# A change to a kernel

A Trainium2 kernel in raw Bass. Each change is traced through the code before it is run; then its result is given, and at the end why.

## The inputs

From the reference program:

~~~python
kernel_name = 'mk_perceiver_d1_seqx_r2_7542b3'
~~~

The reference program's inputs, by name, type and shape:

~~~text
x: float32 [2, 512, 512]
ctx_1024: float32 [2, 8192, 512]
L0_xattn_w_q: float32 [512, 512]
L0_xattn_w_kv: float32 [512, 64]
L0_xattn_w_concat: float32 [512, 512]
L0_attn_w_qkv: float32 [512, 1536]
L0_attn_b_qkv: float32 [1536]
L0_attn_w_proj: float32 [512, 512]
L0_attn_b_proj: float32 [512]
L0_ffn_gate_w: float32 [512, 8]
L0_ffn_Wu: float32 [8, 512, 128]
L0_ffn_Wv: float32 [8, 512, 128]
L0_ffn_Wo: float32 [8, 128, 512]
~~~

## The kernel

This version passes the check below. Parts that the changes do not touch are left out, as marked.

~~~python
from contextlib import ExitStack
import concourse.bass as bass
from concourse import mybir
ALU = mybir.AluOpType
ACT = mybir.ActivationFunctionType
F32 = mybir.dt.float32
F32R = mybir.dt.float32r
F16 = mybir.dt.float16
BF16 = mybir.dt.bfloat16
I32 = mybir.dt.int32
AX = mybir.AxisListType.X
P = 128
N_BANK = 512
DH = 32
SHIFT_UNIT = 64.0
EPS_LN = 1e-5
EPS_Z = 1e-8
EXPONENT_BITS = 0x7F800000
GAP_LIMIT = 60.0
def perceiver_block(nc, x, ctx_in, w_q, w_kv, w_concat, w_qkv, b_qkv, w_proj, b_proj, gate_w, w_u, w_v, w_o, out):
    B, L, D = x.shape
    M = ctx_in.shape[1]
    H = D // DH
    E, _, R = w_u.shape
    DC = D // P
    LT = L // P
    TT = B * LT
    NG = B * M // N_BANK
    GB = NG // B
    KT = M // P
    UNITS = B * H
    STEPS = KT // 2
    NP = 8
    LEAD = 5
    SCALE = float(DH) ** -0.5
    CONSTS = 2 + 4 + 9 + E
    OC = 2 * DH + 1
    with ExitStack() as stack:
        def sb(name, shape, dt=F32):
            return stack.enter_context(nc.sbuf_tensor(name, shape, dt))
        def sem(name):
            return stack.enter_context(nc.semaphore(name))
        psum = stack.enter_context(nc.psum_tensor("psum", [P, 8, N_BANK], F32))
        resid = sb("resid", [P, TT, D])
        wkv_hi = sb("wkv_hi", [P, DC, 4 * DH], F32R)
        with ExitStack() as same:
            wkv_sb = same.enter_context(nc.sbuf_tensor("wkv_sb", [P, DC, 4, DH], F32))
# ... lines 48 to 74 left out
        with ExitStack() as same:
            arena = same.enter_context(nc.sbuf_tensor("arena", [P, 176 * 256 + 64], F32))
        def parts_of_arena(prefix, blocks, holder):
            made, at = {}, 0
            for kib, size in list(blocks.items()) + [(176.25, 0)]:
                if kib > at:
                    holder.enter_context(nc.sbuf_tensor("%s_gap%d" % (prefix, at), [P, int((kib - at) * 256)], F32))
                if size:
                    made[kib] = holder.enter_context(nc.sbuf_tensor("%s_%d" % (prefix, kib), [P, size * 256], F32R))
                at = kib + size
            return made
# ... lines 86 to 89 left out
        def region(kib, shape, dt=F32):
            n = 1
            for s in shape:
                n *= s
            size = 4 if dt == F32 else 2
            a = arena[:, int(kib * 256):int(kib * 256) + n * size // 4]
            if size == 2:
                a = a.bitcast(dt)
            names = "abcd"[:len(shape)]
            if len(shape) == 1:
                return a
            return a.rearrange("p (%s) -> p %s" % (" ".join(names), " ".join(names)), **dict(zip(names, shape)))
        featT = region(160.25, [DC, TT * P])
        def chunks(part, n):
            return part[:].rearrange("p (a n) -> p a n", a=n)
# ... lines 105 to 122 left out
        heads = region(64, [TT, D])
        qlo = region(120.25, [2 * DC, N_BANK], F16)
        wc_sb = region(146, [DC, D])
        qpos = region(160.25, [DC, N_BANK])
        qneg = region(168.25, [DC, N_BANK])
        box_hi = [region(128.25, [DC, N_BANK], F16), region(144.25, [DC, N_BANK], F16)]
        box_lo = [region(132.25, [DC, N_BANK], F16), region(148.25, [DC, N_BANK], F16)]
        wqkv_sb = [region(8 * i, [DC, D]) for i in range(3)]
        wqkv_lo = [chunks(late_parts[8 * i], DC) for i in range(3)]
        wqkv_hi = [chunks(late_parts[32 + 8 * i], DC) for i in range(3)]
        wproj_sb = region(24, [DC, D])
        wproj_lo = chunks(late_parts[24], DC)
        wproj_hi = chunks(late_parts[72], DC)
        feat_hi = chunks(late_parts[160.25], DC)
        feat_lo = chunks(late_parts[56], DC)
        wu_at, wv_at, wo_at = (0, 8), (32, 40), (16, 48)
        def experts_of(part):
            return part[:].rearrange("p (e c r) -> p e c r", e=E // 2, c=DC)
        wu_sb, wv_sb = ([region(k, [E // 2, DC, R]) for k in at] for at in (wu_at, wv_at))
        wu_lo, wv_lo = ([experts_of(late_parts[k]) for k in at] for at in (wu_at, wv_at))
        wu_hi, wv_hi = ([experts_of(late_parts[k]) for k in at] for at in ((80, 88), (96, 104)))
        wo_sb = [region(k, [E // 2, D]) for k in wo_at]
        wo_lo = [chunks(late_parts[k], E // 2) for k in wo_at]
        wo_hi = [chunks(late_parts[k], E // 2) for k in (112, 120)]
        xn2 = region(144, [TT, D])
        qf = region(80, [DC, B * L])
        kf = region(96, [TT, D])
        vf = region(112, [TT, DC, P + 1])
        bias_kv = region(129, [2 * D])
        state = region(133, [B * DC, P + 4])
        ela = region(138, [2, N_BANK])
        elb = region(142, [1, N_BANK])
        la = region(144, [TT, D])
        bproj_sb = sb("bproj_sb", [P, D])
        bq_sb = sb("bq_sb", [P, DC])
        gate_sb = sb("gate_sb", [P, DC, E])
        gate_hi = sb("gate_hi", [P, DC, E], F32R)
        gate_lo = sb("gate_lo", [P, DC, E], F32R)
        lg_rows = region(145, [B, N_BANK])
        lg = sb("lg", [P, TT, E])
        gate = sb("gate", [P, TT, E])
        gmax = sb("gmax", [P, TT])
        gsum = sb("gsum", [P, TT])
        ge = sb("ge", [P, TT, E])
        cmpa = region(24, [TT * E, E])
        cmpb = region(26, [TT * E, E])
        lower = sb("lower", [P, E, E])
        rank = sb("rank", [P, TT, E])
        zden = sb("zden", [P, 2, 2, 4])
        ffe = region(137, [2, N_BANK])
        fft = region(141, [2, N_BANK])
        ffs = late_parts[128][:].rearrange("p (h s n) -> p h s n", h=2, s=2)
        ffs_hi, ffs_lo = ffs[:, 0], ffs[:, 1]
        names = """x_loaded0 x_loaded1 wq_loaded wkv_loaded ctx_loaded0 ctx_loaded1 ctx_loaded2 ctx_loaded3 consts_ready
            dve_link act_link bn_done std_done xn_ready xT_tp xT_copied q_mm q_copied
            ctx_tp ctxT_copied ctxT_split wkv_split ext_ready key_hi unit_rows kv_mm kv_copied stat_done kparts_ready v_scaled q_ready qparts_loaded0 qparts_loaded1 wc_loaded v_tp v_hi v_copied
            max_scores max_read shift_cols shift_tp shift_ready shift_loaded shift_final q_hi qpos_ready qneg_ready box_mm box_hi_ready box_ready box_read box_loaded gap_ready gap_count flag_ready
            scores_ready exp_done lo_ready prob_slot_free out_slot_free heads_ready sums_done
            late_loaded concat_tp concat_copied concat_mm concat_added ffnw_loaded bias_loaded
            qkv_q qkv_qexp qkv_qdone qkv_k qkv_kb qkv_kexp qkv_kdone qkv_v qkv_vdone state_mm state_done
            la_mm la_done la_tp la_copied proj_mm proj_added
            xT_split wq_high wq_split wqkv_high wqkv_split wproj_high wproj_split ffnw_high ffnw_split la_split
            gate_high gate_split logit_rows logit_rows_copied logit_tp logit_read logit_done gate_exp gate_done ffn_u ffn_v ffn_sigmoid ffn_s ffn_s_hi ffn_s_split ffn_y ffn_added out_done""".split()
        s = {n: sem(n) for n in names}
        wq_loaded, wkv_loaded, consts_ready = (s[n] for n in ("wq_loaded", "wkv_loaded", "consts_ready"))
        ctx_loaded = [s[f"ctx_loaded{i}"] for i in range(4)]
        x_dram = x.rearrange("b (t p) d -> p (b t) d", p=P)
        out_dram = out.rearrange("b (t p) d -> p (b t) d", p=P)
        ctx_dram = ctx_in.rearrange("b m d -> (b m) d").rearrange("(g t p) d -> g p t d", p=P, t=4)
        block = stack.enter_context(nc.Block())
        @block.sync
        def _(sp):
            def load(dst, src, signal):
                return sp.dma_start(dst, src).then_inc(signal, 16)
            for b in range(B):
                load(resid[:, b * LT:(b + 1) * LT], x_dram[:, b * LT:(b + 1) * LT], s[f"x_loaded{b}"])
            load(wq_sb, w_q.rearrange("(c p) n -> p c n", p=P), wq_loaded)
            for c in range(4):
                load(ctx_ring[:, c], ctx_dram[c], ctx_loaded[c])
                if c == 0:
                    for i in range(4):
                        lo = 0 if i < 3 else DH
                        load(wkv_sb[:, :, i, :], w_kv.rearrange("(c p) n -> p c n", p=P)[:, :, lo:lo + DH], wkv_loaded)
            with sp.Fori(1, NG // 4) as i:
                for c in range(4):
                    sp.wait_ge(s["ctx_tp"], i * 8 + (2 * c - 6))
                    load(ctx_ring[:, c], ctx_dram[bass.ds(4 * i + c, 1)].rearrange("g p t d -> p (g t) d"), ctx_loaded[c])
            qv = qparts.rearrange("p (c j) l -> p c j l", j=4)
            sp.wait_ge(s["v_tp"], KT // 16)
            sp.wait_ge(s["kparts_ready"], 1)
            for b in range(B):
                sp.wait_ge(s["q_ready"], b + 1)
                cs = slice(b * DC, (b + 1) * DC)
                for j in range(4):
                    rows = slice(DH * j, DH * (j + 1))
                    load(qv[0:DH, cs, j, :], qhi[rows, cs, :], s[f"qparts_loaded{b}"])
                    load(qv[DH:2 * DH, cs, j, :], qhi[rows, cs, :], s[f"qparts_loaded{b}"])
                    load(qv[2 * DH:3 * DH, cs, j, :], qlo[rows, cs, :], s[f"qparts_loaded{b}"])
            for b in range(B):
                sp.wait_ge(s["box_ready"], b + 1)
                for c in range(DC):
                    load(qv[3 * DH:3 * DH + 1, b * DC + c], box_hi[b][0:4, c], s["box_loaded"])
                    load(qv[3 * DH + 1:3 * DH + 2, b * DC + c], box_lo[b][0:4, c], s["box_loaded"])
            sp.wait_ge(s["box_loaded"], 32 * B * DC)
            sp.wait_ge(s["flag_ready"], 1)
            with sp.If(sp.value_load(go_general[0:1, 0:1], min_val=0, max_val=1) > 0):
                sp.wait_ge(s["shift_ready"], 2)
# ... lines 230 to 236 left out
            load(wc_sb, w_concat.rearrange("(c p) n -> p c n", p=P), s["wc_loaded"])
            load(bproj_sb[:], b_proj.rearrange("(a n) -> a n", a=1).broadcast_to([P, D]), s["bias_loaded"])
            sp.dma_start(bq_sb[:], b_qkv[0:D].rearrange("(c p) -> p c", p=P), allow_slow_non_contiguous=True)\
                .then_inc(s["bias_loaded"], 16)
            load(gate_sb[:], gate_w.rearrange("(c p) e -> p c e", p=P), s["bias_loaded"])
# ... lines 242 to 255 left out
            for t in range(TT):
                sp.wait_ge(s["ffn_added"], (E - 1) * TT + t + 1)
                load(out_dram[:, t], resid[:, t], s["out_done"])
            sp.wait_ge(s["out_done"], 16 * TT)
        @block.gpsimd
        def _(pool):
            done = [0]
            def step(ins):
                done[0] += 1
                ins.then_inc(consts_ready, 1)
                pool.wait_ge(consts_ready, done[0])
# ... lines 267 to 285 left out
        def _(act):
            def layernorm_std(k):
                act.wait_ge(s["bn_done"], k + 1)
                nc.scalar.activation(std[:], mv[:, :, 1], ACT.Sqrt).then_inc(s["std_done"], 1)
# ... lines 290 to 299 left out
            def copy_context(c, group):
                for half in range(2):
                    act.wait_ge(s["ctx_tp"], group * 2 + (half + 1))
                    if half == 0:
                        act.wait_ge(s["kv_mm"], group + 1)
                    nc.scalar.copy(ctxT_hi[:, c % 2, 2 * half:2 * half + 2, :],
                                   psum[:, 2 * half:2 * half + 2, :]).then_inc(s["ctxT_copied"], 1)
            def copy_keys(c, group):
                act.wait_ge(s["kv_mm"], group + 3)
                nc.scalar.activation(kvT[:, bass.ds(group * N_BANK, N_BANK)], psum[:, 4 + c % 2, :], ACT.Copy,
                                     accum_out=kstat[:, 2, bass.ds(group, 1)]).then_inc(s["kv_copied"], 1)
            def some(start, size):
                return slice(start, start + size) if isinstance(start, int) else bass.ds(start, size)
            def scale_keys(b, start, size):
                keys = some(start, size)
                nc.scalar.activation(kparts[0:3 * DH, keys], kvT[0:3 * DH, keys], ACT.Copy,
                                     scale=kinv[0:3 * DH, b:b + 1]).then_inc(s["key_hi"], 1)
            def scale_values(i, j):
                keys = slice((4 * i + j) * N_BANK, (4 * i + j + 1) * N_BANK) if isinstance(i, int) else \
                    bass.ds(i * (4 * N_BANK) + j * N_BANK, N_BANK)
                turn = slice(i, i + 1) if isinstance(i, int) else bass.ds(i, 1)
                nc.scalar.activation(vT[0][DH * j:DH * (j + 1), turn].rearrange("p i n -> p (i n)"), kvT[3 * DH:4 * DH, keys],
                                     ACT.Copy, scale=kinv[3 * DH:4 * DH, 0:1]).then_inc(s["v_scaled"], 1)
# ... lines 323 to 346 left out
            def queries_above(b):
                if b:
                    act.wait_ge(s["box_mm"], b * DC)
                nc.scalar.activation(qpos, qT[:, b * DC:(b + 1) * DC], ACT.Relu, scale=qpow[:, b:b + 1])\
                    .then_inc(s["qpos_ready"], 1)
            def queries_high(b):
                cs = slice(b * DC, (b + 1) * DC)
                nc.scalar.activation(qhi[:, cs], qT[:, cs], ACT.Copy, scale=qpow[:, b:b + 1]).then_inc(s["q_hi"], 1)
            def values_high(i):
                act.wait_ge(s["v_tp"], i + 1)
                nc.scalar.copy(v_sb[:, 16 * i:16 * (i + 1), 0:DH].rearrange("p (j t) d -> p j t d", j=4),
                               psum[:, (i + 4) % 8, :].rearrange("p (t j d) -> p j t d", t=4, j=4)).then_inc(s["v_hi"], 1)
            def bound_high(b):
                act.wait_ge(s["box_mm"], (b + 1) * DC)
                if b:
                    act.wait_ge(s["q_ready"], 1)
                nc.scalar.copy(box_hi[b][0:4], psum[0:4, b * DC:(b + 1) * DC, :]).then_inc(s["box_hi_ready"], 1)
# ... lines 364 to 376 left out
                nc.scalar.activation(vT[1][DH * j:DH * (j + 1)], groups[:, :, j], ACT.Copy,
                                     scale=kinv[3 * DH:4 * DH, 1:2]).then_inc(s["v_scaled"], 1)
            bound_high(1)
            for i in range(KT // 16, B * KT // 16):
                values_high(i)
            act.wait_ge(consts_ready, CONSTS)
            nc.scalar.activation(warm[:, 0:1], ident[:, 0:1], ACT.Exp).then_inc(s["act_link"], 1)
            def exp_round(step0):
                for j in range(NP):
                    act.wait_ge(s["scores_ready"], step0 + (j + 1))
                    act.wait_ge(s["prob_slot_free"], step0 + (j + 1))
                    sl = 2 * (j % 2)
                    nc.scalar.activation(prob[:, j], psum[:, sl:sl + 2, :].rearrange("p a n -> p (a n)"),
                                         ACT.Exp, scale=SCALE).then_inc(s["exp_done"], 1)
            def copy_sums(u, slot):
                act.wait_ge(s["prob_slot_free"], u * STEPS + (STEPS + NP))
                nc.scalar.copy(sums[:, bass.ds(u, 1)].rearrange("p u t c -> p (u t c)"),
                               psum[:, 4 + slot, 0:LT * OC]).then_inc(s["out_slot_free"], 1)
            def exp_unit(u, before=None):
                exp_round(u * STEPS)
                if before is not None:
                    copy_sums(*before)
                with act.Fori(1, STEPS // NP) as i:
                    exp_round(i * NP + u * STEPS)
            exp_unit(0)
            exp_unit(1, (0, 0))
            with act.Fori(1, UNITS // 2) as pair:
                exp_unit(pair * 2, (pair * 2 - 1, 1))
                exp_unit(pair * 2 + 1, (pair * 2, 0))
            copy_sums(UNITS - 1, 1)
            for i in range(TT):
                act.wait_ge(s["concat_tp"], i + 1)
                nc.scalar.activation(featT[:, :, i * P:(i + 1) * P],
                                     psum[:, i % 2, :].rearrange("p (c q) -> p c q", c=DC), ACT.Copy,
                                     scale=vpow[:, i // LT:i // LT + 1]).then_inc(s["concat_copied"], 1)
            act.wait_ge(s["late_loaded"], 64)
            for part in range(3):
                nc.scalar.copy(wqkv_hi[part], wqkv_sb[part])\
                    .then_inc(s["wqkv_high"], 1)
            nc.scalar.copy(wproj_hi, wproj_sb).then_inc(s["wproj_high"], 1)
            act.wait_ge(s["bias_loaded"], 64)
            nc.scalar.copy(gate_hi[:], gate_sb[:]).then_inc(s["gate_high"], 1)
            layernorm_std(1)
            for i in range(2 * DC):
                b, c = divmod(i, DC)
                act.wait_ge(s["xT_tp"], 2 * DC + i + 1)
                nc.scalar.copy(feat_hi[:, c, b * L:(b + 1) * L], psum[:, i, :]).then_inc(s["xT_copied"], 1)
            act.wait_ge(s["bias_loaded"], 64)
            for i in range(2 * DC):
                b, c = divmod(i, DC)
                act.wait_ge(s["qkv_q"], i + 1)
                if i >= 2:
                    act.wait_ge(s["qkv_qdone"], i - 1)
                nc.scalar.activation(ela[:, i % 2], psum[:, i % 2, :], ACT.Exp,
                                     bias=bq_sb[:, c:c + 1]).then_inc(s["qkv_qexp"], 1)
            for t in range(TT):
                act.wait_ge(s["qkv_kb"], t + 1)
                if t == 0:
                    act.wait_ge(s["qkv_qdone"], 2 * DC)
                else:
                    act.wait_ge(s["qkv_kdone"], max(t - 1, 1))
                nc.scalar.activation(ela[:, t % 2], kf[:, t], ACT.Exp).then_inc(s["qkv_kexp"], 1)
            act.wait_ge(s["ffnw_loaded"], 16 * (2 * E + 2))
            act.wait_ge(s["la_mm"], TT)
            for i in range(TT):
                act.wait_ge(s["la_tp"], i + 1)
                nc.scalar.copy(feat_hi[:, :, i * P:(i + 1) * P],
                               psum[:, 4 + i % 2, :].rearrange("p (c q) -> p c q", c=DC)).then_inc(s["la_copied"], 1)
                if i < E:
                    half, e = divmod(i, E // 2)
                    for high, loaded in ((wu_hi, wu_sb), (wv_hi, wv_sb), (wo_hi, wo_sb)):
                        nc.scalar.copy(high[half][:, e], loaded[half][:, e]).then_inc(s["ffnw_high"], 1)
            layernorm_std(2)
            for i in range(2 * DC):
                b, c = divmod(i, DC)
                act.wait_ge(s["xT_tp"], 4 * DC + i + 1)
                nc.scalar.copy(feat_hi[:, c, b * L:(b + 1) * L], psum[:, i, :]).then_inc(s["xT_copied"], 1)
            for b in range(B):
                act.wait_ge(s["logit_rows"], b + 1)
                nc.scalar.copy(lg_rows[0:E, b], psum[0:E, 6 + b, :]).then_inc(s["logit_rows_copied"], 1)
            def products_high(i):
                act.wait_ge(s["ffn_s"], i + 1)
                if i >= 2:
                    act.wait_ge(s["ffn_y"], (i - 1) * LT)
                nc.scalar.copy(ffs_hi[:, i % 2], fft[:, i % 2]).then_inc(s["ffn_s_hi"], 1)
            def sigmoid(i):
                act.wait_ge(s["ffn_u"], i + 1)
                if i >= 2:
                    act.wait_ge(s["ffn_s"], i - 1)
                nc.scalar.activation(ffe[:, i % 2], psum[:, i % 2, :], ACT.Sigmoid).then_inc(s["ffn_sigmoid"], 1)
            sigmoid(0)
            products_high(0)
            act.wait_ge(s["logit_done"], 1)
            nc.scalar.activation(ge[:], lg[:], ACT.Exp).then_inc(s["gate_exp"], 1)
            for i in range(1, E * B):
                sigmoid(i)
                if i >= 2:
                    products_high(i - 1)
            products_high(E * B - 1)
        @block.vector
        def _(dve):
            n = [0]
            def link(ins):
                n[0] += 1
                ins.then_inc(s["dve_link"], 1)
                dve.wait_ge(s["dve_link"], n[0])
            def statistics(t):
                return nc.vector.bn_stats(bn6[:, t], resid[:, t])
            def layernorm(k, dst):
                link(statistics(TT - 1))
                for t in range(TT):
                    last = nc.vector.bn_aggr(mv[:, t], bn6[:, t])
                link(last)
                nc.vector.tensor_scalar(mv[:, :, 1], mv[:, :, 1], EPS_LN, None, ALU.add).then_inc(s["bn_done"], 1)
                dve.wait_ge(s["std_done"], k + 1)
                link(nc.vector.reciprocal(rstd[:], std[:]))
                for t in range(TT):
                    nc.vector.tensor_scalar(dst[:, t], resid[:, t], mv[:, t, 0:1], rstd[:, t:t + 1],
                                            ALU.subtract, ALU.mult).then_inc(s["xn_ready"], 1)
            for t in range(TT - 1):
# ... lines 497 to 500 left out
            def low_part(dst, src, high):
                return nc.vector.tensor_tensor(dst, src, high.bitcast(F32), ALU.subtract)
            def split_tokens(k, low, high):
                for i in range(2 * DC):
                    b, c = divmod(i, DC)
                    cols = slice(b * L, (b + 1) * L)
                    dve.wait_ge(s["xT_copied"], 2 * DC * k + i + 1)
                    low_part(low[:, c, cols], psum[:, i, :], high[:, c, cols]).then_inc(s["xT_split"], 1)
            dve.wait_ge(s["wq_high"], 1)
            low_part(wq_lo, wq_sb, wq_hi).then_inc(s["wq_split"], 1)
# ... lines 511 to 515 left out
            def split_context(c, group):
                for half in range(2):
                    dve.wait_ge(s["ctxT_copied"], group * 2 + (half + 1))
                    fs = slice(2 * half, 2 * half + 2)
                    nc.vector.tensor_tensor(ctxT_lo[:, c % 2, fs, :], psum[:, fs, :], ctxT_hi[:, c % 2, fs, :].bitcast(F32),
                                            ALU.subtract).then_inc(s["ctxT_split"], 1)
            def extremes(group):
                dve.wait_ge(s["kv_copied"], group + 1)
                src = kvT[:, bass.ds(group * N_BANK, N_BANK)]
                nc.vector.tensor_reduce(kstat[:, 0, bass.ds(group, 1)], src, AX, ALU.max)
                nc.vector.tensor_reduce(kstat[:, 1, bass.ds(group, 1)], src, AX, ALU.min).then_inc(s["stat_done"], 1)
            def key_low(b, start, size, count):
                dve.wait_ge(s["key_hi"], count)
                keys = slice(start, start + size) if isinstance(start, int) else bass.ds(start, size)
                return nc.vector.scalar_tensor_tensor(kparts[DH:2 * DH, keys], kvT[DH:2 * DH, keys],
                                                      kinv[DH:2 * DH, b:b + 1], kparts[DH:2 * DH, keys],
                                                      ALU.mult, ALU.subtract)
            def box_of_keys(b):
                dve.wait_ge(s["stat_done"], GB * (b + 1))
                gs = slice(b * GB, (b + 1) * GB)
                nc.vector.tensor_reduce(kext[:, b, 0:1], kstat[:, 0, gs], AX, ALU.max)
                nc.vector.tensor_reduce(kext[:, b, 2:3], kstat[:, 2, gs], AX, ALU.add)
                link(nc.vector.tensor_reduce(kext[:, b, 1:2], kstat[:, 1, gs], AX, ALU.min))
                bb = slice(b, b + 1)
                link(nc.vector.scalar_tensor_tensor(kabs[:, bb], kext[:, b, 1:2], -1.0, kext[:, b, 0:1],
                                                    ALU.mult, ALU.max))
                link(nc.vector.tensor_scalar(kabs[:, bb], kabs[:, bb], 1e-30, None, ALU.max))
                link(nc.vector.tensor_scalar(kpow[:, bb].bitcast(I32), kabs[:, bb].bitcast(I32), EXPONENT_BITS, None,
                                             ALU.bitwise_and))
# ... lines 545 to 565 left out
            def queries_below(b):
                if b:
                    dve.wait_ge(s["box_mm"], b * DC)
                nc.vector.tensor_scalar(qneg, qT[:, b * DC:(b + 1) * DC], qpow[:, b:b + 1], 0.0, ALU.mult, ALU.min)\
                    .then_inc(s["qneg_ready"], 1)
# ... lines 571 to 596 left out
            def queries_low(b):
                cs = slice(b * DC, (b + 1) * DC)
                dve.wait_ge(s["q_hi"], b + 1)
                nc.vector.scalar_tensor_tensor(qlo[:, cs], qT[:, cs], qpow[:, b:b + 1], qhi[:, cs],
                                               ALU.mult, ALU.subtract).then_inc(s["q_ready"], 1)
            def value_low(i):
                dve.wait_ge(s["v_hi"], i + 1)
                tiles = slice(16 * i, 16 * (i + 1))
                v_of = v_sb[:, tiles].rearrange("p (j t) c -> p j t c", j=4)
                nc.vector.tensor_tensor(v_of[:, :, :, DH:2 * DH], psum[:, (i + 4) % 8, :].rearrange("p (t j d) -> p j t d", t=4, j=4),
                                        v_of[:, :, :, 0:DH], ALU.subtract).then_inc(s["v_copied"], 1)
            def bound(b):
                dve.wait_ge(s["box_hi_ready"], b + 1)
                nc.vector.tensor_tensor(box_lo[b][0:4], psum[0:4, b * DC:(b + 1) * DC, :], box_hi[b][0:4], ALU.subtract)\
                    .then_inc(s["box_ready"], 1)
                nc.vector.tensor_reduce(gap[DH:DH + 4, b:b + 1], psum[DH:DH + 4, b * DC:(b + 1) * DC, :].rearrange("p a n -> p (a n)"),
                                        AX, ALU.max).then_inc(s["box_read"], 1)
            queries_low(0)
            nc.vector.memset(v_sb[:, :, 2 * DH:OC], 1.0)
# ... lines 616 to 623 left out
            dve.wait_ge(s["box_read"], B)
            link(nc.vector.tensor_reduce(gap_ok[DH:DH + 4, 0:1], gap[DH:DH + 4, :], AX, ALU.max))
            nc.vector.tensor_scalar(gap_ok[DH:DH + 4, 1:2], gap_ok[DH:DH + 4, 0:1], GAP_LIMIT / SCALE, None, ALU.is_le)\
                .then_inc(s["gap_ready"], 1)
# ... lines 628 to 631 left out
                value_low(i)
            dve.wait_ge(s["flag_ready"], 1)
            with dve.If(dve.value_load(go_general[0:1, 0:1], min_val=0, max_val=1) > 0):
                for b in range(B):
                    with dve.Fori(0, H) as h:
                        for t in range(LT):
                            for k in range(4):
                                i0 = b * H * 16 + t * 4 + k
                                dve.wait_ge(s["max_scores"], h * 16 + i0 + 1)
                                sl = 4 * (k % 2)
                                nc.vector.tensor_reduce(rowmax[:, bass.ds(h + b * H, 1), t, k:k + 1],
                                                        psum[:, sl:sl + 4, :].rearrange("p a n -> p (a n)"),
                                                        AX, ALU.max).then_inc(s["max_read"], 1)
                dve.wait_ge(s["max_read"], 2 + UNITS * 16)
                nc.vector.tensor_reduce(shiftc[:], rowmax[:].rearrange("p u t k -> p (u t) k"), AX, ALU.max)\
                    .then_inc(s["shift_cols"], 1)
                dve.wait_ge(s["shift_tp"], 1)
                nc.vector.tensor_scalar(shift_hi[:], psum[:, 0, 0:P], -1.0 / SHIFT_UNIT, None, ALU.mult)\
                    .then_inc(s["shift_ready"], 1)
                dve.wait_ge(s["shift_ready"], 1)
                nc.vector.scalar_tensor_tensor(shift_lo[:], psum[:, 0, 0:P], -1.0 / SHIFT_UNIT, shift_hi[:],
                                               ALU.mult, ALU.subtract).then_inc(s["shift_ready"], 1)
            with dve.Fori(0, UNITS * STEPS // NP) as i:
                for j in range(0, NP, 2):
                    dve.wait_ge(s["exp_done"], i * NP + (j + 4))
                    both = prob[:, j:j + 2].rearrange("p a n -> p (a n)")
                    hi = both.bitcast(BF16).rearrange("p (n two) -> p n two", two=2)[:, :, 1]
                    nc.vector.tensor_tensor(prob_lo[:, j:j + 2].rearrange("p a n -> p (a n)"), both, hi, ALU.subtract)\
                        .then_inc(s["lo_ready"], 1)
            dve.wait_ge(s["out_slot_free"], UNITS + 2)
            for b in range(B):
                us = slice(b * H, (b + 1) * H)
                nc.vector.reciprocal(sum_rec[:, us], sums[:, us, :, 2 * DH]).then_inc(s["sums_done"], 1)
                nc.vector.tensor_tensor(sums[:, us, :, 0:DH], sums[:, us, :, 0:DH], sums[:, us, :, DH:2 * DH], ALU.add)\
                    .then_inc(s["sums_done"], 1)
                dve.wait_ge(s["sums_done"], 2 * (b + 1))
                for t in range(LT):
                    nc.vector.tensor_tensor(heads[:, b * LT + t].rearrange("p (h d) -> p h d", d=DH), sums[:, us, t, 0:DH],
                                            sum_rec[:, us, t:t + 1].broadcast_to([P, H, DH]), ALU.mult)\
                        .then_inc(s["heads_ready"], 1)
            for t in range(TT):
                dve.wait_ge(s["concat_mm"], t + 1)
                nc.vector.tensor_tensor(resid[:, t], psum[:, 2 + t % 2, :], resid[:, t], ALU.add)\
                    .then_inc(s["concat_added"], 1)
                dve.wait_ge(s["concat_added"], t + 1)
                if t < TT - 1:
                    statistics(t)
            layernorm(1, xn2)
            def split_wqkv(part):
                dve.wait_ge(s["wqkv_high"], part + 1)
                low_part(wqkv_lo[part], wqkv_sb[part], wqkv_hi[part]).then_inc(s["wqkv_split"], 1)
            split_wqkv(0)
            split_tokens(1, feat_lo, feat_hi)
            def between(i):
                if i in (1, 3):
                    split_wqkv((i + 1) // 2)
                if i == 4:
                    dve.wait_ge(s["gate_high"], 1)
                    low_part(gate_lo[:], gate_sb[:], gate_hi[:]).then_inc(s["gate_split"], 1)
                if i == 5:
                    dve.wait_ge(s["wproj_high"], 1)
                    low_part(wproj_lo, wproj_sb, wproj_hi).then_inc(s["wproj_split"], 1)
                link(nc.vector.tensor_tensor(resid[:, i], resid[:, i], bproj_sb[:], ALU.add))
            dve.wait_ge(s["bias_loaded"], 64)
            for i in range(2 * DC):
                b, c = divmod(i, DC)
                dve.wait_ge(s["qkv_qexp"], i + 1)
                link(nc.vector.tensor_scalar(elb[:, 0], psum[:, i % 2, :], bq_sb[:, c:c + 1], 0.0, ALU.add, ALU.max))
                nc.vector.scalar_tensor_tensor(qf[:, c, b * L:(b + 1) * L], ela[:, i % 2], 1.0, elb[:, 0],
                                               ALU.min, ALU.add).then_inc(s["qkv_qdone"], 1)
                dve.wait_ge(s["qkv_qdone"], i + 1)
                between(i)
            link(nc.vector.memset(vf[:, :, :, P:P + 1], 1.0))
            for t in range(TT):
                dve.wait_ge(s["qkv_k"], t + 1)
                nc.vector.tensor_tensor(kf[:, t], psum[:, 2 + t % 2, :], bias_kv[:, 0:D], ALU.add).then_inc(s["qkv_kb"], 1)
                dve.wait_ge(s["qkv_v"], t + 1)
                nc.vector.tensor_tensor(vf[:, t, :, 0:P], psum[:, 4 + t % 2, :].rearrange("p (c n) -> p c n", c=DC),
                                        bias_kv[:, D:2 * D].rearrange("p (c n) -> p c n", c=DC), ALU.add)\
                    .then_inc(s["qkv_vdone"], 1)
                dve.wait_ge(s["qkv_kexp"], t + 1)
                link(nc.vector.tensor_scalar(kf[:, t], kf[:, t], 0.0, None, ALU.max))
                nc.vector.scalar_tensor_tensor(kf[:, t], ela[:, t % 2], 1.0, kf[:, t], ALU.min, ALU.add)\
                    .then_inc(s["qkv_kdone"], 1)
            for i in range(2 * DC):
                dve.wait_ge(s["state_mm"], i + 1)
                ps = psum[:, i % 2, :]
                nc.vector.tensor_tensor(state[:, i, 0:P], ps[:, 0:P], blockmask[:, 0:P], ALU.mult)
                nc.vector.tensor_scalar(state[:, i, P:P + 4], blockmask[:, P:P + 4], ps[:, P:P + 1], None, ALU.mult)\
                    .then_inc(s["state_done"], 1)
            for t in range(TT):
                dve.wait_ge(s["la_mm"], t + 1)
                sl = 2 * (t % 2)
                o = psum[:, sl:sl + 2, 0:2 * (P + 4)].rearrange("p a (c n) -> p a c n", c=2)
                link(nc.vector.tensor_scalar(zden[:], o[:, :, :, P:P + 4], EPS_Z, None, ALU.add))
                link(nc.vector.reciprocal(zden[:], zden[:]))
                for a in range(2):
                    last = nc.vector.tensor_tensor(
                        la[:, t, a * 256:(a + 1) * 256].rearrange("p (c j d) -> p c j d", c=2, j=4),
                        o[:, a, :, 0:P].rearrange("p c (j d) -> p c j d", j=4),
                        zden[:, a].rearrange("p c (j o) -> p c j o", o=1).broadcast_to([P, 2, 4, DH]), ALU.mult)
                last.then_inc(s["la_done"], 1)
                dve.wait_ge(s["la_done"], t + 1)
            def add_projection(t):
                dve.wait_ge(s["proj_mm"], t + 1)
                nc.vector.tensor_tensor(resid[:, t], psum[:, 6 + t % 2, :], resid[:, t], ALU.add)\
                    .then_inc(s["proj_added"], 1)
            def split_expert(k):
                dve.wait_ge(s["ffnw_high"], 3 * (k + 1))
                half, e = divmod(k, E // 2)
                for low, loaded, high in ((wu_lo, wu_sb, wu_hi), (wv_lo, wv_sb, wv_hi), (wo_lo, wo_sb, wo_hi)):
                    last = low_part(low[half][:, e], loaded[half][:, e], high[half][:, e])
                last.then_inc(s["ffnw_split"], 1)
            for t in range(TT):
                cols = slice(t * P, (t + 1) * P)
                dve.wait_ge(s["la_copied"], t + 1)
                low_part(feat_lo[:, :, cols], psum[:, 4 + t % 2, :].rearrange("p (c q) -> p c q", c=DC), feat_hi[:, :, cols])\
                    .then_inc(s["la_split"], 1)
                if t:
                    add_projection(t - 1)
                    dve.wait_ge(s["proj_added"], t)
                    statistics(t - 1)
                if 1 <= t <= 2:
                    split_expert(t - 1)
            add_projection(TT - 1)
            dve.wait_ge(s["proj_added"], TT)
            layernorm(2, xn2)
            split_tokens(2, feat_lo, feat_hi)
            def add_experts(i):
                e, b = divmod(i, B)
                for t in range(LT):
                    k = i * LT + t
                    dve.wait_ge(s["ffn_y"], k + 1)
                    tok = b * LT + t
                    if e:
                        dve.wait_ge(s["ffn_added"], k - B * LT + 1)
                    nc.vector.scalar_tensor_tensor(resid[:, tok], psum[:, 4 + k % 4, :], gate[:, tok, e:e + 1],
                                                   resid[:, tok], ALU.mult, ALU.add).then_inc(s["ffn_added"], 1)
            def expert_products(i):
                dve.wait_ge(s["ffn_sigmoid"], i + 1)
                if i >= 2:
                    dve.wait_ge(s["ffn_s_hi"], i - 1)
                link(nc.vector.tensor_tensor(fft[:, i % 2], psum[:, i % 2, :], ffe[:, i % 2], ALU.mult))
                dve.wait_ge(s["ffn_v"], i + 1)
                nc.vector.tensor_tensor(fft[:, i % 2], psum[:, 2 + i % 2, :], fft[:, i % 2], ALU.mult)\
                    .then_inc(s["ffn_s"], 1)
                dve.wait_ge(s["ffn_s_hi"], i + 1)
                low_part(ffs_lo[:, i % 2], fft[:, i % 2], ffs_hi[:, i % 2]).then_inc(s["ffn_s_split"], 1)
# ... lines 780 to 785 left out
            for e in range(E):
# ... lines 787 to 791 left out
                link(nc.vector.tensor_tensor(cb, cb, lower[:, e:e + 1, :].broadcast_to([P, TT, E]), ALU.mult))
            link(nc.vector.tensor_tensor(cmpa, cmpa, cmpb, ALU.add))
            link(nc.vector.tensor_reduce(rank[:].rearrange("p t e -> p (t e)"), cmpa, AX, ALU.add))
            link(nc.vector.tensor_scalar(rank[:], rank[:], 1.5, None, ALU.is_lt))
            link(nc.vector.tensor_reduce(gmax[:], lg[:], AX, ALU.max))
            nc.vector.tensor_tensor(lg[:], lg[:], gmax[:].rearrange("p (t o) -> p t o", o=1).broadcast_to([P, TT, E]),
                                    ALU.subtract).then_inc(s["logit_done"], 1)
            dve.wait_ge(s["gate_exp"], 1)
            link(nc.vector.tensor_tensor(gate[:], ge[:], rank[:], ALU.mult))
            link(nc.vector.tensor_reduce(gsum[:], gate[:], AX, ALU.add))
            link(nc.vector.reciprocal(gsum[:], gsum[:]))
            link(nc.vector.tensor_tensor(gate[:], gate[:],
# ... lines 804 to 811 left out
        def _(pe):
            def transpose_tokens(k, src):
                for i in range(2 * DC):
                    b, c = divmod(i, DC)
                    if c == 0:
                        pe.wait_ge(s["xn_ready"], k * TT + (b + 1) * LT)
                    for t in range(LT):
                        last = nc.tensor.transpose(psum[:, i, t * P:(t + 1) * P],
                                                   src[:, b * LT + t, c * P:(c + 1) * P], ident[:])
                    last.then_inc(s["xT_tp"], 1)
            def split_products(dst, left, right, signal):
                pairs = [(left[0](c), right[0](c)) for c in range(DC)] + [(left[0](c), right[1](c)) for c in range(DC)] + \
                    [(left[1](c), right[0](c)) for c in range(DC)]
                for n, (l, r) in enumerate(pairs):
                    last = nc.tensor.matmul(dst, l, r, start=(n == 0), stop=(n == len(pairs) - 1))
                last.then_inc(signal, 1)
            def parts(high, low, cols):
                return lambda c: high[:, c, cols], lambda c: low[:, c, cols]
            pe.wait_ge(consts_ready, 2)
            transpose_tokens(0, xnorm)
            pe.wait_ge(s["wq_split"], 1)
            for i in range(2 * DC):
                b, m = divmod(i, DC)
                if m == 0:
                    pe.wait_ge(s["xT_split"], (b + 1) * DC)
                split_products(psum[:, i, :], parts(wq_hi, wq_lo, slice(m * P, (m + 1) * P)),
                               parts(x_hi, x_lo, slice(b * L, (b + 1) * L)), s["q_mm"])
            pe.wait_ge(s["q_copied"], 2 * DC)
            pe.wait_ge(s["wkv_split"], 1)
            pe.sem_inc(s["kv_mm"], 2)
            def transpose_context(c, loaded, copied):
                pe.wait_ge(ctx_loaded[c], loaded)
                for half in range(2):
                    if copied is not None:
                        pe.wait_ge(s["ctxT_split"], copied + half)
                    for cc in range(2):
                        for t in range(4):
                            f = 2 * half + cc
                            last = nc.tensor.transpose(psum[:, f, t * P:(t + 1) * P],
                                                       ctx_ring[:, c, t, f * P:(f + 1) * P], ident[:])
                    last.then_inc(s["ctx_tp"], 1)
            def multiply_context(c, copied, free):
                pe.wait_ge(s["ctxT_split"], copied)
                if free is not None:
                    pe.wait_ge(s["kv_copied"], free)
                products = [(w, t, f) for f in range(DC) for w, t in ((wkv_hi, ctxT_hi), (wkv_hi, ctxT_lo), (wkv_lo, ctxT_hi))]
                for n, (w, t, f) in enumerate(products):
                    last = nc.tensor.matmul(psum[:, 4 + c % 2, :], w[:, f], t[:, c % 2, f, :],
                                            start=(n == 0), stop=(n == len(products) - 1))
                last.then_inc(s["kv_mm"], 1)
# ... lines 862 to 880 left out
            def transpose_values(banks):
                for i in banks:
                    b, turn = divmod(i, KT // 16)
                    for t in range(4):
                        last = nc.tensor.transpose(psum[:, (i + 4) % 8, t * P:(t + 1) * P], vT[b][:, turn, t * P:(t + 1) * P],
                                                   ident[:])
                    last.then_inc(s["v_tp"], 1)
            def bound(b):
                pe.wait_ge(s["qneg_ready"], b + 1)
                pe.wait_ge(s["qpos_ready"], b + 1)
                for c in range(DC):
                    nc.tensor.matmul(psum[0:DH + 4, b * DC + c, :], boxw[:, b, 0], qpos[:, c], start=True, stop=False)
                    nc.tensor.matmul(psum[0:DH + 4, b * DC + c, :], boxw[:, b, 1], qneg[:, c], start=False, stop=True)\
                        .then_inc(s["box_mm"], 1)
# ... lines 895 to 932 left out
            def scores(b, h, step, j, count):
                pe.wait_ge(s["exp_done"], count)
                q = qparts[0:3 * DH + 2, bass.ds(h + b * H, 1), :].rearrange("p u q -> p (u q)")
                for a in range(2):
                    keys = kparts[0:3 * DH + 2, bass.ds(step * (2 * P) + (b * M + a * P), P)]
                    last = nc.tensor.matmul(psum[:, 2 * (j % 2) + a, :], keys, q, start=True, stop=True)
                last.then_inc(s["scores_ready"], 1)
# ... lines 940 to 951 left out
            def unit(b, h, slot, nxt):
                u = h + b * H
                pe.wait_ge(s["out_slot_free"], u + 1)
                nc.tensor.matmul(psum[:, 4 + slot, 0:LT * OC], zeros[:], kparts[0:DH, 0:LT * OC], start=True, stop=False,
                                 skip_group_check=True)
                def round_of_steps(i, last_round):
                    for j in range(NP):
                        step = i * NP + j
                        count = u * STEPS + step
                        if not (last_round and j >= NP - LEAD):
                            scores(b, h, step + LEAD, j + LEAD, count + (LEAD + 1))
                        elif nxt is not None:
                            scores(nxt[0], nxt[1], j - (NP - LEAD), j + LEAD, count + (LEAD + 1))
                        values(b, step, j, u * (STEPS // 2) + i * (NP // 2) + (j // 2 + 1), slot, last_round and j == NP - 1)
                with pe.Fori(0, STEPS // NP - 1) as i:
                    round_of_steps(i, False)
                round_of_steps(STEPS // NP - 1, True)
            pe.wait_ge(consts_ready, CONSTS)
            for j in range(LEAD):
                scores(0, 0, j, j, j + 1)
            for b in range(B):
                with pe.Fori(0, H // 2 - 1) as pair:
                    unit(b, pair * 2, 0, (b, pair * 2 + 1))
                    unit(b, pair * 2 + 1, 1, (b, pair * 2 + 2))
                unit(b, H - 2, 0, (b, H - 1))
                unit(b, H - 1, 1, (b + 1, 0) if b + 1 < B else None)
            pe.wait_ge(s["wc_loaded"], 16)
            def token_products(src_rows, dst, weights, cols, signal):
                for c in range(DC):
                    last = nc.tensor.matmul(dst, featT[:, c, src_rows], weights[:, c, cols],
                                            start=(c == 0), stop=(c == DC - 1))
                last.then_inc(signal, 1)
            def concat(t):
                pe.wait_ge(s["concat_copied"], t + 1)
                if t >= 2:
                    pe.wait_ge(s["concat_added"], t - 1)
                token_products(slice(t * P, (t + 1) * P), psum[:, 2 + t % 2, :], wc_sb, slice(0, D), s["concat_mm"])
            for t in range(TT):
                pe.wait_ge(s["heads_ready"], t + 1)
                if t >= 2:
                    pe.wait_ge(s["concat_copied"], t - 1)
                for c in range(DC):
                    last = nc.tensor.transpose(psum[:, t % 2, c * P:(c + 1) * P], heads[:, t, c * P:(c + 1) * P], ident[:])
                last.then_inc(s["concat_tp"], 1)
                if t:
                    concat(t - 1)
            concat(TT - 1)
            transpose_tokens(1, xn2)
            pe.wait_ge(s["wqkv_split"], 1)
            for i in range(2 * DC):
                b, m = divmod(i, DC)
                if m == 0:
                    pe.wait_ge(s["xT_split"], (b + 3) * DC)
                if i >= 2:
                    pe.wait_ge(s["qkv_qdone"], i - 1)
                split_products(psum[:, i % 2, :], parts(wqkv_hi[0], wqkv_lo[0], slice(m * P, (m + 1) * P)),
                               parts(feat_hi, feat_lo, slice(b * L, (b + 1) * L)), s["qkv_q"])
            pe.wait_ge(s["wqkv_split"], 3)
            for t in range(TT):
                rows = slice(t * P, (t + 1) * P)
                if t >= 2:
                    pe.wait_ge(s["qkv_kb"], t - 1)
                split_products(psum[:, 2 + t % 2, :], parts(feat_hi, feat_lo, rows), parts(wqkv_hi[1], wqkv_lo[1], slice(0, D)),
                               s["qkv_k"])
                if t >= 2:
                    pe.wait_ge(s["qkv_vdone"], t - 1)
                split_products(psum[:, 4 + t % 2, :], parts(feat_hi, feat_lo, rows), parts(wqkv_hi[2], wqkv_lo[2], slice(0, D)),
                               s["qkv_v"])
            pe.wait_ge(s["qkv_qdone"], 2 * DC)
            for i in range(2 * DC):
                b, c = divmod(i, DC)
                pe.wait_ge(s["qkv_kdone"], (b + 1) * LT)
                pe.wait_ge(s["qkv_vdone"], (b + 1) * LT)
                if i >= 2:
                    pe.wait_ge(s["state_done"], i - 1)
                for t in range(LT):
                    last = nc.tensor.matmul(psum[:, i % 2, 0:P + 1], kf[:, b * LT + t, c * P:(c + 1) * P],
                                            vf[:, b * LT + t, c, :], start=(t == 0), stop=(t == LT - 1))
                last.then_inc(s["state_mm"], 1)
            pe.wait_ge(s["state_done"], 2 * DC)
            for t in range(TT):
                if t >= 2:
                    pe.wait_ge(s["la_done"], t - 1)
                for c in range(DC):
                    last = nc.tensor.matmul(psum[:, 2 * (t % 2) + c // 2, (c % 2) * (P + 4):(c % 2 + 1) * (P + 4)],
                                            qf[:, c, t * P:(t + 1) * P], state[:, (t // LT) * DC + c, :],
                                            start=True, stop=True)
                last.then_inc(s["la_mm"], 1)
            pe.wait_ge(s["wproj_split"], 1)
            def project(t):
                pe.wait_ge(s["la_split"], t + 1)
                if t >= 2:
                    pe.wait_ge(s["proj_added"], t - 1)
                split_products(psum[:, 6 + t % 2, :], parts(feat_hi, feat_lo, slice(t * P, (t + 1) * P)),
                               parts(wproj_hi, wproj_lo, slice(0, D)), s["proj_mm"])
            for t in range(TT):
                pe.wait_ge(s["la_done"], t + 1)
                if t >= 2:
                    pe.wait_ge(s["la_split"], t - 1)
                for c in range(DC):
                    last = nc.tensor.transpose(psum[:, 4 + t % 2, c * P:(c + 1) * P], la[:, t, c * P:(c + 1) * P], ident[:])
                last.then_inc(s["la_tp"], 1)
                if t:
                    project(t - 1)
            project(TT - 1)
            transpose_tokens(2, xn2)
            pe.wait_ge(s["xT_split"], 6 * DC)
            pe.wait_ge(s["gate_split"], 1)
            for b in range(B):
                split_products(psum[0:E, 6 + b, :], parts(gate_hi, gate_lo, slice(0, E)),
                               parts(feat_hi, feat_lo, slice(b * L, (b + 1) * L)), s["logit_rows"])
            def transpose_logits():
                pe.wait_ge(s["logit_rows_copied"], B)
                for t in range(TT):
                    last = nc.tensor.transpose(psum[:, 7, t * E:(t + 1) * E], lg_rows[0:E, t // LT, (t % LT) * P:(t % LT + 1) * P],
                                               ident[0:E, 0:E])
                last.then_inc(s["logit_tp"], 1)
# ... lines 1069 to 1084 left out
            for i in range(E * B):
# ... lines 1086 to 1090 left out
                for bank, high, low, signal in ((0, wu_hi, wu_lo, s["ffn_u"]), (2, wv_hi, wv_lo, s["ffn_v"])):
                    split_products(psum[:, bank + i % 2, :], parts(high[half][:, k_half], low[half][:, k_half], slice(0, R)),
                                   parts(feat_hi, feat_lo, slice(b * L, (b + 1) * L)), signal)
                if i:
                    expert_out(i - 1)
# ... lines 1096 to 1098 left out
_INS = ['x', 'ctx_1024', 'L0_xattn_w_q', 'L0_xattn_w_kv', 'L0_xattn_w_concat', 'L0_attn_w_qkv', 'L0_attn_b_qkv',
        'L0_attn_w_proj', 'L0_attn_b_proj', 'L0_ffn_gate_w', 'L0_ffn_Wu', 'L0_ffn_Wv', 'L0_ffn_Wo']
_OUTS = [((2, 512, 512), 'float32')]
def kernel(**inputs):
# ... lines 1103 to 1108 left out
    for name in _INS:
        a = _np.ascontiguousarray(inputs[name])
        arrays[f"in_{name}_dram"] = a
        args.append(nc.dram_tensor(f"in_{name}_dram", a.shape, _mybir.dt.from_np(a.dtype), kind="ExternalInput").ap())
    for i, (shape, dtype) in enumerate(_OUTS):
        dt = _mybir.dt.from_np(_np.dtype(dtype))
        args.append(nc.dram_tensor(f"out_{i}_dram", shape, dt, kind="ExternalOutput").ap())
# ... lines 1116 to 1120 left out
~~~

## The check

Each version is built for the chip and then run in the instruction-level simulator with its race detector on. The run must end, and the outputs must be finite and agree with the reference within bounds. A version can fail by a data race, a semaphore race, a deadlock, NaN or inf, wrong values, a read of memory that it has not written, or a refusal by the build. The simulator fills memory that was never written with NaN and refuses most reads of bytes that still belong to an earlier tile.

## Change 1, to the kernel above

~~~diff
--- before.py
+++ after.py
@@ -173,6 +173,7 @@
         fft = region(141, [2, N_BANK])
         ffs = late_parts[128][:].rearrange("p (h s n) -> p h s n", h=2, s=2)
         ffs_hi, ffs_lo = ffs[:, 0], ffs[:, 1]
+        q_banks = (0, 1, 6, 7)
         names = """x_loaded0 x_loaded1 wq_loaded wkv_loaded ctx_loaded0 ctx_loaded1 ctx_loaded2 ctx_loaded3 consts_ready
             dve_link act_link bn_done std_done xn_ready xT_tp xT_copied q_mm q_copied
             ctx_tp ctxT_copied ctxT_split wkv_split ext_ready key_hi unit_rows kv_mm kv_copied stat_done kparts_ready v_scaled q_ready qparts_loaded0 qparts_loaded1 wc_loaded v_tp v_hi v_copied
@@ -427,7 +428,7 @@
                 act.wait_ge(s["qkv_q"], i + 1)
                 if i >= 2:
                     act.wait_ge(s["qkv_qdone"], i - 1)
-                nc.scalar.activation(ela[:, i % 2], psum[:, i % 2, :], ACT.Exp,
+                nc.scalar.activation(ela[:, i % 2], psum[:, q_banks[i % 4], :], ACT.Exp,
                                      bias=bq_sb[:, c:c + 1]).then_inc(s["qkv_qexp"], 1)
             for t in range(TT):
                 act.wait_ge(s["qkv_kb"], t + 1)
@@ -682,25 +683,24 @@
                 low_part(wqkv_lo[part], wqkv_sb[part], wqkv_hi[part]).then_inc(s["wqkv_split"], 1)
             split_wqkv(0)
             split_tokens(1, feat_lo, feat_hi)
-            def between(i):
-                if i in (1, 3):
-                    split_wqkv((i + 1) // 2)
-                if i == 4:
+            def between(t):
+                if t == 1:
                     dve.wait_ge(s["gate_high"], 1)
                     low_part(gate_lo[:], gate_sb[:], gate_hi[:]).then_inc(s["gate_split"], 1)
-                if i == 5:
+                if t == 2:
                     dve.wait_ge(s["wproj_high"], 1)
                     low_part(wproj_lo, wproj_sb, wproj_hi).then_inc(s["wproj_split"], 1)
-                link(nc.vector.tensor_tensor(resid[:, i], resid[:, i], bproj_sb[:], ALU.add))
+                link(nc.vector.tensor_tensor(resid[:, t], resid[:, t], bproj_sb[:], ALU.add))
             dve.wait_ge(s["bias_loaded"], 64)
             for i in range(2 * DC):
                 b, c = divmod(i, DC)
                 dve.wait_ge(s["qkv_qexp"], i + 1)
-                link(nc.vector.tensor_scalar(elb[:, 0], psum[:, i % 2, :], bq_sb[:, c:c + 1], 0.0, ALU.add, ALU.max))
+                link(nc.vector.tensor_scalar(elb[:, 0], psum[:, q_banks[i % 4], :], bq_sb[:, c:c + 1], 0.0, ALU.add, ALU.max))
                 nc.vector.scalar_tensor_tensor(qf[:, c, b * L:(b + 1) * L], ela[:, i % 2], 1.0, elb[:, 0],
                                                ALU.min, ALU.add).then_inc(s["qkv_qdone"], 1)
                 dve.wait_ge(s["qkv_qdone"], i + 1)
-                between(i)
+                if i in (1, 3):
+                    split_wqkv((i + 1) // 2)
             link(nc.vector.memset(vf[:, :, :, P:P + 1], 1.0))
             for t in range(TT):
                 dve.wait_ge(s["qkv_k"], t + 1)
@@ -713,6 +713,7 @@
                 link(nc.vector.tensor_scalar(kf[:, t], kf[:, t], 0.0, None, ALU.max))
                 nc.vector.scalar_tensor_tensor(kf[:, t], ela[:, t % 2], 1.0, kf[:, t], ALU.min, ALU.add)\
                     .then_inc(s["qkv_kdone"], 1)
+                between(t)
             for i in range(2 * DC):
                 dve.wait_ge(s["state_mm"], i + 1)
                 ps = psum[:, i % 2, :]
@@ -1002,9 +1003,11 @@
                 b, m = divmod(i, DC)
                 if m == 0:
                     pe.wait_ge(s["xT_split"], (b + 3) * DC)
-                if i >= 2:
-                    pe.wait_ge(s["qkv_qdone"], i - 1)
-                split_products(psum[:, i % 2, :], parts(wqkv_hi[0], wqkv_lo[0], slice(m * P, (m + 1) * P)),
+                if i in (2, 3):
+                    pe.wait_ge(s["xT_split"], 2 * DC + q_banks[i] + 1)
+                if i >= 4:
+                    pe.wait_ge(s["qkv_qdone"], i - 3)
+                split_products(psum[:, q_banks[i % 4], :], parts(wqkv_hi[0], wqkv_lo[0], slice(m * P, (m + 1) * P)),
                                parts(feat_hi, feat_lo, slice(b * L, (b + 1) * L)), s["qkv_q"])
             pe.wait_ge(s["wqkv_split"], 3)
             for t in range(TT):
~~~

### Trace

1. Hunks in order.
- A tuple `q_banks = (0, 1, 6, 7)` is added.
- ACT's exp in the Q phase reads `psum[:, q_banks[i % 4], :]`, where it read `i % 2`.
- `between` now takes t. It splits the gate at t=1, splits wproj at t=2, and adds `bproj_sb` to `resid[:, t]` each time.
- The DVE Q loop reads the new banks and keeps `split_wqkv` at i in (1, 3).
- `between(t)` is called at the end of each trip of the DVE K/V loop.
- The PE Q loop writes four banks. It waits on `xT_split` at i=2,3 and on `qkv_qdone >= i - 3` from i=4.

2. Numbers. From the output shape (2, 512, 512): B=2, L=512, D=512, so DC=4, LT=4, TT=8 and 2*DC=8. A bank is 512 fp32, so each Q product fills one bank exactly. All three engines use the same expression, `q_banks[i % 4]`, giving 0,1,6,7,0,1,6,7. The tuple is defined in the enclosing function before all the engine functions, so each one sees it.

3. Can the first Q writes to banks 6 and 7 meet readers of the transposed tokens? `transpose_tokens(1, xn2)` put tiles in banks 0 to 7. ACT copies each with `xT_copied`. DVE then waits `xT_copied >= 8 + i + 1`, reads `psum[:, i, :]` and increments `xT_split`. The first round left the count at 8, as `2 * DC * k` and the waits `(b + 3) * DC` agree.
- i=0, bank 0: waits 12, so banks 0 to 3 are read.
- i=1, bank 1: covered by the same 12.
- i=2, bank 6: waits 8+6+1 = 15, the increment of the split of bank 6. ACT's copy preceded it through `xT_copied`.
- i=3, bank 7: waits 16, the split of bank 7.
The increments come from one strict FIFO engine and ride on the reading instructions, so 15 does mean bank 6 has been read. The two added waits are exact.

4. Reuse of the banks.
- i=4 writes bank 0 after `xT_split >= 16` and `qkv_qdone >= 1`.
- i=5: bank 1, qdone 2.
- i=6: bank 6, qdone 3.
- i=7: bank 7, qdone 4.
The increment for tile i sits on the `scalar_tensor_tensor` that does not read PSUM. The `tensor_scalar` that does read it is inside `link`, which waits for its completion first, and DVE had waited `qkv_qexp >= i + 1`, so ACT's read is finished too. Both readers are behind the count.

5. Do ACT and DVE meet in one bank? DVE starts tile i after ACT's exp of tile i. ACT then takes tile i+1, in another bank. At i=4 ACT reads bank 0 again, behind `qkv_q >= 5`, and PE wrote that after qdone 1. PE, up to four tiles ahead, never holds a bank still being read.

6. SBUF staging still has two slots. `ela[:, i % 2]` is rewritten by ACT at i=2 after `qkv_qdone >= 1`, and at i=7 after 6, which covers tile 5 in the same slot. `elb[:, 0]` is rewritten only after `dve.wait_ge(s["qkv_qdone"], i + 1)` of the previous trip. The deeper PSUM queue does not outrun them.

7. Accumulation state: each `split_products` runs 12 matmuls with `start` on the first only, and the groups follow one another on PE. The Trainium skill's PSUM page says the first clears has_written bits over its bank and the quadrants it writes. No other group is open in banks 6 and 7, so nothing is lost.

8. Who uses banks 6 and 7 next? `project(0)` writes bank 6, after PE has passed `pe.wait_ge(s["qkv_qdone"], 2 * DC)`. Q tiles 6 and 7 are then consumed. K uses banks 2,3 and V uses 4,5; their transposed tokens were read by count 16, waited at i=3. State products in banks 0,1 follow the same qdone 8 wait.

9. Could the longer lead deadlock? PE at i=2 needs 15 splits. Those need ACT's eight copies, which need PE transposes already issued and nothing from Q. DVE ends `split_tokens` before it needs `qkv_qexp`. PE at i=7 needs qdone 4, and DVE reaches it after splitting part 1 at i=1. `split_wqkv(1)` and `(2)` wait `wqkv_high` 2 and 3, produced by ACT before its Q loop. PE's `wqkv_split >= 3` comes at DVE's i=3. The chain closes.

10. The moved work.
- Gate split at K trip t=1 waits `gate_high`, which ACT raises before `layernorm_std(1)`. PE asks `gate_split` only before the logits.
- wproj split at t=2 waits `wproj_high`. Its in-place output at 24 KiB and its high part at 72 KiB touch neither kf (96), vf (112), qf (80) nor wqkv (0 to 24, 32 to 56). The printed FFN load destinations 0, 8, 16, 32, 40, 48 miss 24. PE asks `wproj_split` after its la products, which need `state_done`, from DVE work after the K/V loop. PE is not needed by that split, so there is no cycle.
- cmpa at 24 KiB is used by DVE only in the gating stage, long after.

11. The bias on the residual: is each tile added once and in time? t runs 0 to 7, the same eight tiles as before. Each add is linked, so `add_projection(t)` later reads finished bytes. Between `layernorm(1)` and that point no printed line reads `resid`. `bproj_sb` is covered by `bias_loaded >= 64`, waited before the Q loop.

12. K/V neighbours. After `qkv_kdone` of trip t, `between(t)` runs on DVE. PE's t+2 waits on `qkv_kb` and `qkv_vdone`, which come earlier in the trip, and ACT's exp waits on kdone. The additions only delay DVE; none of the buffers kf, vf or ela is touched. `link` numbers are assigned in traced order, outside any dynamic loop, so the counts agree with the waits.

13. The SP lines for the FFN loads (242 to 255) are left out; no semaphore total in the diff changes, and the wqkv splits stay in the Q loop. No printed line suggests that those loads depend on the moved adds.

14. Forecast: the version should pass. The riskiest new access is PE's write to bank 6 at i=2, and `pe.wait_ge(s["xT_split"], 2 * DC + q_banks[i] + 1)` closes it with 15. The remaining doubt is the hidden load waits.

Verdict before the run: it passes the check (chance of passing: 96 in 100).

### Result

The version passed the check.

## Why change 1 passed

A near version failed with a data race:

~~~text
PsumBankConflict: PSUM bank conflict (core 0): PE WRITE(psum) and the earlier Activation READ(psum) both use PSUM bank 6, partitions 0-31, and nothing orders them: the earlier instruction is Activation instruction #1244 and engine PE is only synchronized with Activation instructions through #1241.
Prior Instruction I-1208 : ACT TensorCopy wait:S[xT_tp]>=15 out=[dt.float32r@late_parts_160_set+2560:[[4096, 128], [1, 512]]] in=[dt.float32@psum_set+3072:[[4096, 128], [1, 512]]]  update:S[xT_copied]++1
[cut]
~~~

From that version to this one:

~~~diff
--- before.py
+++ after.py
@@ -1004,4 +1004,6 @@
                 if m == 0:
                     pe.wait_ge(s["xT_split"], (b + 3) * DC)
+                if i in (2, 3):
+                    pe.wait_ge(s["xT_split"], 2 * DC + q_banks[i] + 1)
                 if i >= 4:
                     pe.wait_ge(s["qkv_qdone"], i - 3)
~~~

The easiest place to break is PE's write to bank 6 at i=2 of the Q loop. `transpose_tokens(1, xn2)` has filled banks 0 to 7, and each bank is free only after ACT's copy and DVE's `low_part` have read it. The wait at m == 0 is `(b + 3) * DC` = 12 for b=0. With 8 left from the first round, that covers banks 0 to 3 only. Q tiles 2 and 3 go to banks 6 and 7.

The line that keeps this right is `pe.wait_ge(s["xT_split"], 2 * DC + q_banks[i] + 1)`. It gives 15 for bank 6 and 16 for bank 7, and each increment rides on the DVE split that read that bank, itself behind `xT_copied`.

The near version lacks just this wait. Its message names a PE write against an ACT copy in bank 6, with `wait:S[xT_tp]>=15`, the seventh tile of the second round. PE was ordered through Activation #1241 while the copy is #1244. That gap of three matches bank 3 against bank 6. Bank 7 at i=3 is likely open the same way; the message does not name it.

The deciding rule, that two engines must be ordered on one bank and quadrant, comes from the message and from the Trainium skill's PSUM page. From i=4, `qkv_qdone >= i - 3` guards reuse.

On a chip. No chip run of this version is shown, and a pass in the simulator leaves that open.

The trace in hindsight. The forecast was right. Step 3 decided it, with the counts 15 and 16.

Step 9 is false in "Those need ACT's eight copies": 15 splits need `xT_copied` at 15, which is seven copies of this round; the absence of a cycle stands. Step 11 is false in "no printed line reads `resid`": the moved add in `between(t)` reads `resid[:, t]`; it is linked, so `add_projection` still follows it.

Step 3's starting count of 8 rests on a first `split_tokens` call in left-out lines; the waits `(b + 3) * DC` agree with it. Step 13 left the hidden SP loads open, and the pass settles them for the simulator.

To carry over. When a product loop is moved to PSUM banks that an earlier phase filled in another order, recount for each new bank which semaphore value marks its last reader, since the old wait may cover only the low-numbered banks.
